# A change to a kernel

A Trainium2 kernel in raw Bass. Each change is traced through the code before it is run; then its result is given, and at the end why.

## The inputs

The reference program's inputs, by name, type and shape:

~~~text
x: float32 [4, 256, 128]
ctx_1024: float32 [4, 64, 128]
g_xattn: float32 [2]
g_ffn: float32 [2]
L0_xattn_Wq: float32 [128, 128]
L0_xattn_bq: float32 [128]
L0_xattn_Wk: float32 [128, 128]
L0_xattn_bk: float32 [128]
L0_xattn_Wv: float32 [128, 128]
L0_xattn_bv: float32 [128]
L0_ffn_router_w: float32 [8, 128]
L0_ffn_w1: float32 [8, 256, 128]
L0_ffn_w2: float32 [8, 128, 256]
L1_xattn_Wq: float32 [128, 128]
L1_xattn_bq: float32 [128]
L1_xattn_Wk: float32 [128, 128]
L1_xattn_bk: float32 [128]
L1_xattn_Wv: float32 [128, 128]
L1_xattn_bv: float32 [128]
L1_xattn_Wp: float32 [128, 128]
L1_xattn_bp: float32 [128]
L1_ffn_w_gate: float32 [384, 128]
L1_ffn_w_up: float32 [384, 128]
L1_ffn_w_down: float32 [128, 384]
~~~

## The kernel

This version passes the check below. Parts that the changes do not touch are left out, as marked.

~~~python
import numpy as np
D = 128
BATCH, SEQ, CTX = 4, 256, 64
TOKENS = BATCH * SEQ
HALVES = 2
HT = TOKENS // HALVES
TILES = HT // D
BPH = BATCH // HALVES
TPB = SEQ // D
EXPERTS = 8
FC = 2
HEADS, HD = 16, 8
INTER = 384
IC = INTER // D
QBLOCK = 32
NBLK = D // QBLOCK
LN_EPS = 1e-5
QMAX = 32767.0
WQMAX = 7.0
QMIN_SCALE = 1e-12
SIG_STEPS = 65536.0
ROUND = 1.5 * 2.0 ** 23
MAGIC = float(0x5F3759DF)
RS = 0.375 ** 0.5
PA = {"wq": 0, "wkT": 128, "wvT": 256, "ctxT": 384, "rwT": 640, "bq": 648, "bk": 649}
PA_COLS = 650
PB = {"wqT": 0, "wkT": 128, "wvT": 256, "wpT": 384}
PB_COLS = 512
ROW = {"bv0": 0, "bq1": 128, "bk1": 256, "bv1": 384, "bp1": 512, "g": 640}
ROW_COLS = 644
G_XATTN0, G_XATTN1, G_FFN0, G_FFN1 = 0, 1, 2, 3
def build(nc, x, packa, packb, rows, experts, lpbq, gates, out):
# ... lines 33 to 37 left out
    ACT = mybir.ActivationFunctionType
    ALU = mybir.AluOpType
    X = mybir.AxisListType.X
    ctx = ExitStack()
    with ctx:
        def sb(name, shape, dt=f32):
            return ctx.enter_context(nc.sbuf_tensor(name, shape, dt))
        def sem(name):
            return ctx.enter_context(nc.semaphore(name))
        bank = [ctx.enter_context(nc.psum_tensor(f"bank{i}", [128, 512], f32)) for i in range(8)]
# ... lines 48 to 57 left out
        def A(name, n):
            return pa[:, PA[name]:PA[name] + n]
        def B(name):
            return pb[:, PB[name]:PB[name] + D]
        def R(name, n=D):
            return row[0:1, ROW[name]:ROW[name] + n]
        ident = sb("ident", [128, 128])
# ... lines 65 to 70 left out
        number = sb("number", [128, EXPERTS])
        neg_half = sb("neg_half", [128, TILES])
        kT = sb("kT", [128, BATCH * CTX])
        wqk = sb("wqk", [128, BATCH * CTX])
        v0 = sb("v0", [128, HALVES, D])
        k1 = sb("k1", [128, HALVES, D])
# ... lines 77 to 81 left out
        NUM, DEN = D, 2 * HEADS
        kv = sb("kv", [128, BATCH, NUM + DEN])
        tg = sb("tg", [128, 4])
# ... lines 85 to 89 left out
        xn = sb("xn", [128, 8, D])
        xT = sb("xT", [128, TOKENS])
        xhi = sb("xhi", [128, TOKENS], f32r)
        xlo = sb("xlo", [128, TOKENS], f32r)
# ... lines 94 to 101 left out
        NT = HALVES * TILES
        lg_ = sb("lg", [128, NT, EXPERTS])
        best_ = sb("best", [128, NT, EXPERTS])
        place_ = sb("place", [128, NT, EXPERTS], mybir.dt.uint32)
        top1_ = sb("top1", [128, NT, EXPERTS])
        top2_ = sb("top2", [128, NT, EXPERTS])
        gate_ = sb("gate", [128, NT, EXPERTS])
# ... lines 109 to 113 left out
        NB = 4
# ... lines 115 to 122 left out
        w_hi, w_lo = buffers(we_hi, 0, EXPERTS), buffers(we_lo, 0, EXPERTS)
        def raw(e):
            return wexp[:, e * 512:(e + 1) * 512]
        ge, hm = buffers(hidden, 0, NB), buffers(hidden, NB, NB)
        yT = xT
        y0 = sb("y0", [128, TOKENS])
        qe, qn, qmax, inv, qeT, ao, aoT = [], [], [], [], [], [], []
        q_exp, q_soft = sb("q_exp", [128, TOKENS]), sb("q_soft", [128, TOKENS])
        gate_rows = (q_exp, q_soft)
        first_gate = xn[:, :, :].rearrange("p t d -> p (t d)")
        for h in range(HALVES):
            qe.append(q_exp[:, h * HT:(h + 1) * HT])
            qn.append(q_soft[:, h * HT:(h + 1) * HT])
# ... lines 136 to 139 left out
            aoT.append(hidden[:, (4 + h) * 512:(5 + h) * 512])
        x4 = sb("x4", [128, 8, D])
        x4T = sb("x4T", [128, TOKENS])
        wb_max = sb("wb_max", [128, 3 * IC * NBLK])
        wb_s = sb("wb_s", [128, 3 * IC * NBLK])
        wb_r = sb("wb_r", [128, 3 * IC * NBLK])
        wb_i = sb("wb_i", [128, 3 * IC, D])
# ... lines 147 to 166 left out
        STG = ("x", "g", "u", "p", "o")
# ... lines 168 to 186 left out
        pa_in, pb_in, row_in, lpbq_in, out_done = map(
            sem, ("pa_in", "pb_in", "row_in", "lpbq_in", "out_done"))
        const_ready, const_late, number_ready, pool_step = map(
            sem, ("const_ready", "const_late", "number_ready", "pool_step"))
        dve_step, zero_ready, ident_ready = map(sem, ("dve_step", "zero_ready", "ident_ready"))
        kT_mm, kT_ready, v0_mm, v0_ready, g_mm, tg_ready = map(
            sem, ("kT_mm", "kT_ready", "v0_mm", "v0_ready", "g_mm", "tg_ready"))
        wqk_mm, wqk_ready, kv1_mm, k1_ready, k1_soft = map(
            sem, ("wqk_mm", "wqk_ready", "kv1_mm", "k1_ready", "k1_soft"))
# ... lines 196 to 200 left out
        xhi_ready, xlo_ready, rw_ready, lg_mm, lg_read, dm_ready, ex_ready = map(
            sem, ("xhi_ready", "xlo_ready", "rw_ready", "lg_mm", "lg_read", "dm_ready", "ex_ready"))
        gate_ready, gateT_mm = map(sem, ("gate_ready", "gateT_mm"))
        gateT_ready = [sem(f"gateT_ready{h}") for h in range(HALVES)]
        gates_out = [sem(f"gates_out{h}") for h in range(HALVES)]
        third_in = [sem(f"third_in{h}") for h in range(HALVES)]
        first_rows_mm = sem("first_rows_mm")
        rows_in = [sem(f"rows_in{odd}") for odd in range(2)]
        first_in, second_rows, y0_gated = map(sem, ("first_in", "second_rows", "y0_gated"))
        we_high, we_split, z_ready = map(sem, ("we_high", "we_split", "z_ready"))
        gelu_done, gated, hi_done, lo_done, y_done = map(
            sem, ("gelu_done", "gated", "hi_done", "lo_done", "y_done"))
# ... lines 213 to 228 left out
            sem, ("dn_mm", "res_ready", "nx_high", "ohi_dve", "scale_ready"))
        UNITS = EXPERTS * HALVES * FC
        FIRST = HALVES * FC
        NATIVE = (0, 1, EXPERTS - 1)
        Z_ORDER = [0, 1, 4, 5, 2, 3] + list(range(6, UNITS))
        def split(e):
            return e not in NATIVE
        def z_count(u):
            return Z_ORDER.index(u) + 1
        def split_count(u):
            return sum(split(k // FIRST) for k in range(u + 1))
        def slot_user(u):
            return max((k for k in range(u % NB, u, NB) if split(k // FIRST)), default=None)
        DVE_TILES = {1: 2, 2: 4, 3: 2, 4: 2, 5: 2, 6: 2, 7: 2, 8: 2}
# ... lines 243 to 246 left out
        def half(t, h):
            return t[:, h * HT:(h + 1) * HT]
# ... lines 249 to 254 left out
        def _(sp):
# ... lines 256 to 264 left out
            for h in range(HALVES):
                sp.wait_ge(gateT_ready[h], 1)
                sp.dma_start(half(gates, h), half(gateT, h)).then_inc(gates_out[h], 16)
                sp.wait_ge(gates_out[h], 16)
                sp.dma_start(half(gate_rows[0], h), half(gates, h)[2:3, :].broadcast_to([128, HT]))\
                    .then_inc(third_in[h], 16)
            for e in range(3, EXPERTS):
                sp.wait_ge(gated, (e - 2) * HALVES * FC)
                sp.dma_start(gate_rows[e % 2][:, :], gates[e:e + 1, :].broadcast_to([128, TOKENS]))\
                    .then_inc(rows_in[e % 2], 16)
                if e == 3:
                    sp.dma_start(first_gate, gates[0:1, :].broadcast_to([128, TOKENS])).then_inc(first_in, 16)
            for h in range(HALVES):
                sp.wait_ge(res_ready, h + 1)
                sp.dma_start(half(out, h), half(res, h)).then_inc(out_done, 16)
            sp.wait_ge(out_done, 16 * HALVES)
        @block.gpsimd
        def _(pool):
            steps = [0]
            def step(ins):
                steps[0] += 1
                ins.then_inc(pool_step, 1)
                return steps[0]
            def link(ins):
                pool.wait_ge(pool_step, step(ins))
# ... lines 290 to 363 left out
        def _(act):
            def evac(dst, src, ready, n, done):
                act.wait_ge(ready, n)
                act.activation(dst, src, ACT.Copy).then_inc(done, 1)
            def normalise(src, n):
                h = (n - 1) % HALVES
                if n > 2:
                    act.wait_ge(xT_mm, n - 2)
                act.wait_ge(shift_ready, n)
                for t in range(DVE_TILES[n], TILES):
                    last = act.activation(xn[:, h * TILES + t, :], src[:, h * TILES + t, :], ACT.Identity,
                                          bias=shift[:, h, t:t + 1], scale=rstd[:, h, t:t + 1])
                last.then_inc(xn_act, 1)
            def high_weights(e):
                cols = slice(0, 512 if split(e) else 256)
                act.wait_ge(exp_in[2 * e // EXPERTS], 16)
                act.activation(w_hi[e][:, cols], raw(e)[:, cols], ACT.Copy).then_inc(we_high, 1)
            act.dma_start(row[:, :], rows).then_inc(row_in, 16)
            act.wait_ge(g_mm, 1)
            act.activation(tg[:, :], bank[2][:, 0:4], ACT.Tanh).then_inc(tg_ready, 1)
            act.wait_ge(kT_mm, 1)
            act.activation(kT[:, :], bank[0][:, 0:256], ACT.Identity, bias=A("bk", 1)).then_inc(kT_ready, 1)
            normalise(xin, 1)
            act.wait_ge(wqk_mm, 1)
            act.activation(wqk[:, :], bank[5][:, 0:256], ACT.Copy).then_inc(wqk_ready, 1)
            evac(half(xT, 0), bank[6][:, :], xT_mm, 1, xT_ready)
            evac(v0[:, :, :].rearrange("p b d -> p (b d)"), bank[3][:, 0:256], v0_mm, 1, v0_ready)
            evac(k1[:, :, :].rearrange("p b d -> p (b d)"), bank[2][:, 0:256], kv1_mm, 1, k1_ready)
            def exp_scores(h):
                act.wait_ge(s_sub, h + 1)
                act.activation(sc[:, h, :, :], sc[:, h, :, :], ACT.Exp).then_inc(pr_ready, 1)
            def prob_columns(h):
                evac(prT[:, h, :, :].rearrange("p t d -> p (t d)"), bank[3][:, (1 - h) * 256:(2 - h) * 256],
                     prT_mm, h + 1, prT_ready)
            exp_scores(0)
            prob_columns(0)
            evac(half(xT, 1), bank[7][:, :], xT_mm, 2, xT_ready)
            for e in range(4):
                high_weights(e)
            evac(v1[:, :, 0:D], bank[2][:, 256:512].rearrange("p (h d) -> p h d", d=D), kv1_mm, 2, k1_ready)
            exp_scores(1)
            normalise(x2, 3)
            prob_columns(1)
            act.wait_ge(k1_soft, 1)
            act.activation(k1e[:, :, :], k1[:, :, :], ACT.Exp).then_inc(k1_soft, 1)
            evac(half(xhi, 0), bank[0][:, :], xT_mm, 3, xhi_ready)
            act.activation(table_load[:, 0:1], row[0:1, 0:1], ACT.Gelu)
            def gelu(u):
                act.wait_ge(z_ready, z_count(u))
                if FIRST <= u < 2 * FIRST:
                    act.wait_ge(y_done, u - NB + 1)
                elif u >= 2 * FIRST:
                    act.wait_ge(gated, u - NB - FIRST + 1)
                act.activation(ge[u % NB][:, :], bank[4 + u % NB][:, :], ACT.Gelu).then_inc(gelu_done, 1)
            def high(u):
                act.wait_ge(gated, u - FIRST + 1)
                if slot_user(u) is not None:
                    act.wait_ge(y_done, slot_user(u) + 1)
                act.activation(h_hi[u % NB][:, :], hm[u % NB][:, :], ACT.Copy).then_inc(hi_done, 1)
            def gate_tanh(h):
                act.wait_ge(dm_ready, h + 1)
                act.activation(ex_[:, h, :], g2_[:, h, :], ACT.Tanh, scale=0.5).then_inc(ex_ready, 1)
            def gate_columns(h):
                act.wait_ge(gateT_mm, h + 1)
                act.activation(half(gateT, h), bank[2 + h][0:EXPERTS, :], ACT.Copy).then_inc(gateT_ready[h], 1)
            def second_gate(h):
                act.wait_ge(first_rows_mm, h + 1)
                act.activation(half(gate_rows[1], h), bank[2 + h][:, :], ACT.Copy).then_inc(second_rows, 1)
            def weight_columns(c):
                act.wait_ge(wT_mm, c + 1)
                src = bank[c % 2][:, 0:IC * D].rearrange("p (c d) -> p c d", d=D)
                k = slice(IC * c, IC * c + IC)
                act.activation(wT_hi[:, k, :], src, ACT.Copy)
                act.activation(wT[:, k, :], src, ACT.Copy).then_inc(wT_ready, 1)
            gelu(0)
            gelu(1)
            gate_tanh(0)
            normalise(x2, 4)
            gelu(4)
            evac(half(xhi, 1), bank[1][:, :], xT_mm, 4, xhi_ready)
            second_gate(0)
            gelu(5)
            high_weights(4)
            gelu(2)
            gelu(3)
            high_weights(5)
            gate_columns(0)
            gate_tanh(1)
            high_weights(6)
            gelu(6)
            second_gate(1)
            gate_columns(1)
            high_weights(7)
            gelu(7)
            gelu(8)
            gelu(9)
            for u in range(2 * FIRST, UNITS):
                if split(u // FIRST):
                    high(u)
                if u + 2 < UNITS:
                    gelu(u + 2)
                if u in (23, 25, 27):
                    weight_columns((u - 23) // 2)
            act.activation(table_load[:, 1:2], row[0:1, 0:1], ACT.Exp)
            for k in range(BPH):
                evac(kv_raw[:, k, :, :].rearrange("p h d -> p (h d)"), bank[2 + k][:, 0:HALVES * (D + 1)],
# ... lines 470 to 518 left out
        def _(dve):
            steps = [0]
            def step(ins):
                steps[0] += 1
                ins.then_inc(dve_step, 1)
                return steps[0]
            def link(ins):
                dve.wait_ge(dve_step, step(ins))
# ... lines 527 to 598 left out
            def add_attention(h):
# ... lines 600 to 604 left out
                                                    in0=bank[4 + 2 * h + b][:, k * D:(k + 1) * D],
                                                    scalar=ssum[:, h, slot:slot + 1],
                                                    in1=xin[:, h * TILES + t, :], op0=ALU.mult, op1=ALU.add)
                link(last)
            def low_tokens(h):
                dve.wait_ge(xhi_ready, h + 1)
                dve.tensor_tensor(half(xlo, h), bank[h][:, :], half(xhi, h).bitcast(f32), ALU.subtract)\
                    .then_inc(xlo_ready, 1)
            def router_tiles(h):
                return (tiles(t, h) for t in (lg_, best_, place_, top1_, top2_, gate_))
            wide_gates = [128, TILES, EXPERTS]
            def over(t):
                return t.broadcast_to(wide_gates)
            def top_two(h):
                lg, best, place, top1, top2, gate = router_tiles(h)
                order = number[:, :].unsqueeze(1).broadcast_to(wide_gates)
                dve.wait_ge(number_ready, 1)
                dve.wait_ge(lg_mm, h + 1)
                dve.tensor_copy(lg, bank[2 + h][:, 0:TILES * EXPERTS].rearrange("p (t e) -> p t e", e=EXPERTS))\
                    .then_inc(lg_read, 1)
                dve.wait_ge(lg_read, h + 1)
                for t in range(TILES):
                    n = step(dve.max(best[:, t, :], lg[:, t, :]))
                dve.wait_ge(dve_step, n)
                dve.tensor_tensor(g2_[:, h, :], best[:, :, 1], best[:, :, 0], ALU.subtract).then_inc(dm_ready, 1)
                for t in range(TILES):
                    n = step(dve.max_index(place[:, t, :], best[:, t, :], lg[:, t, :]))
                dve.wait_ge(dve_step, n)
                step(dve.tensor_tensor(top1, order, over(place[:, :, 0:1]), ALU.is_equal))
                return step(dve.tensor_tensor(top2, order, over(place[:, :, 1:2]), ALU.is_equal))
# ... lines 635 to 654 left out
            def keys_sum():
                dve.wait_ge(k1_soft, 2)
                step(dve.tensor_reduce(k1sum[:, :], keys_by_head(k1e), X, ALU.add))
            def keys_softmax(n):
                dve.wait_ge(dve_step, n)
                link(dve.reciprocal(k1max[:, :], k1sum[:, :]))
                dve.tensor_tensor(keys_by_head(k1), keys_by_head(k1e),
                                  k1max[:, :].unsqueeze(2).broadcast_to(kwide), ALU.mult).then_inc(k1_soft, 1)
# ... lines 663 to 683 left out
            low_tokens(0)
            add_attention(1)
            statistics(x2, 1)
            n = top_two(0)
            normalise(x2, 4)
            gates_of(0, n)
            low_tokens(1)
            def gate_unit(u):
                e, h = u // FIRST, (u // FC) % HALVES
                dve.wait_ge(gelu_done, u + 1)
                if e == 1:
                    dve.wait_ge(second_rows, h + 1)
                elif e == 2:
                    dve.wait_ge(third_in[h], 16)
                elif u % FIRST == 0:
                    dve.wait_ge(rows_in[e % 2], 16 * ((e - 1) // 2))
                if u >= 2 * FIRST:
                    if split(e - 1):
                        dve.wait_ge(hi_done, split_count(u - NB))
                    else:
                        dve.wait_ge(y_done, u - NB + 1)
                dve.tensor_tensor(hm[u % NB][:, :], ge[u % NB][:, :], half(gate_rows[e % 2], h), ALU.mult)\
                    .then_inc(gated, 1)
            def low(u):
                dve.wait_ge(hi_done, split_count(u))
                if slot_user(u) is not None:
                    dve.wait_ge(y_done, slot_user(u) + 1)
                dve.tensor_tensor(h_lo[u % NB][:, :], hm[u % NB][:, :], h_hi[u % NB][:, :].bitcast(f32),
                                  ALU.subtract).then_inc(lo_done, 1)
            def first_expert(h):
                dve.wait_ge(first_in, 16)
                dve.wait_ge(y_done, FIRST)
                dve.tensor_tensor(half(y0, h), bank[h][:, :], half(first_gate, h), ALU.mult).then_inc(y0_gated, 1)
            gate_unit(4)
            gate_unit(5)
            n = top_two(1)
            gates_of(1, n)
            keys_sum()
            keys_softmax(steps[0])
            for u in range(5, UNITS):
                if u + 1 < UNITS:
                    gate_unit(u + 1)
                if split(u // FIRST):
                    low(u)
                if u == 7:
                    weight_scales()
                elif u == 12:
                    weight_rounds()
                elif u == 15:
                    weight_values()
                elif u in (18, 19):
                    first_expert(u - 18)
            def experts_sum(h):
                dve.wait_ge(y_done, UNITS - 2 * (HALVES - 1 - h))
                dve.wait_ge(y0_gated, h + 1)
                dve.tensor_tensor(half(yT, h), bank[2 + h][:, :], half(y0, h), ALU.add).then_inc(yT_ready, 1)
            experts_sum(0)
            experts_sum(1)
# ... lines 742 to 933 left out
        def _(pe):
            mm = pe.matmul
            def keep_warm(b, n):
                for _ in range(n):
                    mm(bank[b][:, 0:256], zero16[:, 0:128], zero16[:, 0:256], start=True, stop=True)
            WARM_XN = {5: (7, 0), 6: (7, 0), 7: (1, 4), 8: (1, 20)}
# ... lines 940 to 953 left out
            def three(dst, whi, wlo, xh, xl, start, stop, low_ready=None):
                mm(dst, whi, xh, start=start, stop=False)
                mm(dst, wlo, xh, start=False, stop=False)
                if low_ready:
                    pe.wait_ge(*low_ready)
                return mm(dst, whi, xl, start=False, stop=stop)
# ... lines 960 to 963 left out
            def context_rows(dst, w, bias):
                mm(dst, ones[0:1, 0:128], bias.unsqueeze(1).broadcast_to([1, HALVES, D]), start=True, stop=False)
                for h in range(HALVES):
                    last = mm(dst[:, h * D:(h + 1) * D], A("ctxT", 256)[:, h * 128:(h + 1) * 128], w,
                              start=False, stop=(h == HALVES - 1))
                return last
            def score_bias(h):
                b = slice(h * BPH * CTX, (h + 1) * BPH * CTX)
                mm(bank[h][:, 0:TILES * CTX], A("bq", 1).broadcast_to([128, 128]),
                   kT[:, b].unsqueeze(1).broadcast_to([128, TPB, BPH * CTX]), start=True, stop=False)
# ... lines 974 to 982 left out
            def prob_columns(h):
                pe.wait_ge(pr_ready, h + 1)
                for k in range(TPB):
                    at = (1 - h) * 256 + k * D
                    last = pe.transpose(bank[3][:, at:at + D],
                                        sc[:, h, k * BPH:(k + 1) * BPH, :].rearrange("p b c -> p (b c)"),
                                        ident[:, :])
                last.then_inc(prT_mm, 1)
            def attend(h):
                pe.wait_ge(prT_ready, h + 1)
                for k in range(TPB):
                    for b in range(BPH):
                        rows_ = slice(b * CTX, (b + 1) * CTX)
                        last = mm(bank[4 + 2 * h + b][:, k * D:(k + 1) * D], prT[rows_, h, k, :], v0[rows_, h, :],
                                  start=True, stop=True)
                last.then_inc(pv_mm, 1)
            pe.wait_ge(zero_ready, 1)
            keep_warm(7, 9)
            pe.wait_ge(const_ready, 1)
            pe.wait_ge(row_in, 16)
            mm(bank[2][:, 0:4], ones[0:1, 0:128], R("g", 4), start=True, stop=True).then_inc(g_mm, 1)
            keep_warm(7, 9)
            pe.wait_ge(pa_in, 16)
            mm(bank[0][:, 0:256], A("wkT", D), A("ctxT", 256), start=True, stop=True).then_inc(kT_mm, 1)
            context_rows(bank[3][:, 0:256], A("wvT", D), R("bv0")).then_inc(v0_mm, 1)
            pe.wait_ge(kT_ready, 1)
            mm(bank[5][:, 0:256], A("wq", D), kT[:, :], start=True, stop=True).then_inc(wqk_mm, 1)
            keep_warm(7, 5)
            pe.wait_ge(ident_ready, 4)
            normalised(bank[6], 1)
            score_bias(0)
            keep_warm(7, 3)
            pe.wait_ge(wqk_ready, 1)
            score_products(0)
            pe.wait_ge(pb_in, 16)
            pe.wait_ge(tg_ready, 1)
            context_rows(bank[2][:, 0:256], B("wkT"), R("bk1")).then_inc(kv1_mm, 1)
            keep_warm(7, 5)
            pe.wait_ge(v0_ready, 1)
            prob_columns(0)
            normalised(bank[7], 2)
            score_bias(1)
            attend(0)
            keep_warm(6, 2)
            score_products(1)
            context_rows(bank[2][:, 256:512], B("wvT"), R("bv1")).then_inc(kv1_mm, 1)
            keep_warm(6, 12)
            prob_columns(1)
            normalised(bank[0], 3)
            attend(1)
            keep_warm(1, 4)
            def logits(h):
                pe.wait_ge(xlo_ready, h + 1)
                for t in range(TILES):
                    k = slice(h * HT + t * D, h * HT + (t + 1) * D)
                    at = t * EXPERTS
                    last = three(bank[2 + h][:, at:at + EXPERTS], xhi[:, k], xlo[:, k], rw_hi[:, :], rw_lo[:, :],
                                 True, True)
                    if t < TILES - 1:
                        keep_warm(1, 2 - h)
                last.then_inc(lg_mm, 1)
            def z_unit(u):
                e, h, c = u // FIRST, (u // FC) % HALVES, u % FC
                if u % FIRST == 0:
                    pe.wait_ge(we_split, e + 1)
                if u >= NB:
                    pe.wait_ge(gelu_done, z_count(u - NB))
                k = slice(c * D, (c + 1) * D)
                three(bank[4 + u % NB][:, :], w_hi[e][:, k], w_lo[e][:, k], half(xhi, h), half(xlo, h),
                      True, True).then_inc(z_ready, 1)
            def first_pair(h):
                pe.wait_ge(we_split, 1)
                pe.wait_ge(xhi_ready, h + 1)
                for u in range(FC * h, FC * h + FC):
                    k = slice(u % FC * D, (u % FC + 1) * D)
                    mm(bank[4 + u][:, :], w_hi[0][:, k], half(xhi, h), start=True, stop=False)
                    mm(bank[4 + u][:, :], w_lo[0][:, k], half(xhi, h), start=False, stop=False)
                pe.wait_ge(xlo_ready, h + 1)
                for u in range(FC * h, FC * h + FC):
                    k = slice(u % FC * D, (u % FC + 1) * D)
                    mm(bank[4 + u][:, :], w_hi[0][:, k], half(xlo, h), start=False, stop=True).then_inc(z_ready, 1)
            def y_first(u):
                h, c = (u // FC) % HALVES, u % FC
                k = slice(256 + c * D, 256 + (c + 1) * D)
                pe.wait_ge(gelu_done, z_count(u))
                mm(bank[h][:, :], raw(0)[:, k], ge[u % NB][:, :], start=c == 0, stop=c == FC - 1).then_inc(y_done, 1)
            def y_unit(u):
                e, h, c = u // FIRST, (u // FC) % HALVES, u % FC
                k = slice(256 + c * D, 256 + (c + 1) * D)
                start, stop = e == 1 and c == 0, e == EXPERTS - 1 and c == FC - 1
                if split(e):
                    pe.wait_ge(hi_done, split_count(u))
                    last = three(bank[2 + h][:, :], w_hi[e][:, k], w_lo[e][:, k], h_hi[u % NB][:, :],
                                 h_lo[u % NB][:, :], start, stop, (lo_done, split_count(u)))
                else:
                    pe.wait_ge(gated, u - FIRST + 1)
                    if e == 1:
                        pe.wait_ge(gateT_ready[h], 1)
                    last = mm(bank[2 + h][:, :], raw(e)[:, k], hm[u % NB][:, :], start=start, stop=stop)
                last.then_inc(y_done, 1)
            def weight_columns(c):
                pe.wait_ge(wb_ready, 1)
                pe.wait_ge(y0_gated, HALVES)
                if c >= 2:
                    pe.wait_ge(wT_ready, c - 1)
                for k in range(IC):
                    last = pe.transpose(bank[c % 2][:, k * D:(k + 1) * D], wb_i[:, IC * c + k, :], ident[:, :])
                last.then_inc(wT_mm, 1)
# ... lines 1091 to 1094 left out
                                        ident[:, :])
                last.then_inc(yN_mm, 1)
            def gate_columns(h):
                pe.wait_ge(second_rows, h + 1)
                for t in range(TILES):
                    last = pe.transpose(bank[2 + h][0:EXPERTS, t * D:(t + 1) * D], gate_[:, h * TILES + t, :],
                                        ident[:, :])
                last.then_inc(gateT_mm, 1)
            def second_gate(h):
                pe.wait_ge(lg_read, h + 1)
                pe.wait_ge(gate_ready, h + 1)
                for t in range(TILES):
                    last = mm(bank[2 + h][:, t * D:(t + 1) * D],
                              gate_[:, h * TILES + t, 1:2].broadcast_to([128, 128]), ident[:, :],
                              start=True, stop=True)
                last.then_inc(first_rows_mm, 1)
            pe.wait_ge(exp_in[0], 16)
            first_pair(0)
            pe.wait_ge(rw_ready, 1)
            pe.wait_ge(k1_ready, 2)
            logits(0)
            y_first(0)
            y_first(1)
            z_unit(4)
            z_unit(5)
            normalised(bank[1], 4)
            second_gate(0)
            first_pair(1)
            logits(1)
            gate_columns(0)
            y_first(2)
            y_first(3)
            z_unit(6)
            second_gate(1)
            gate_columns(1)
            z_unit(7)
            for u in range(FIRST, UNITS):
                if u == UNITS - 1:
                    experts_to_tokens(0)
                y_unit(u)
                if u + NB < UNITS:
                    z_unit(u + NB)
                if u in (22, 24, 26):
                    weight_columns((u - 22) // 2)
            def key_products():
                pe.wait_ge(k1_soft, 3)
                for k in range(BPH):
# ... lines 1142 to 1229 left out
def kernel(**inputs):
# ... lines 1231 to 1251 left out
    args = [nc.dram_tensor(k, v.shape, _mybir.dt.from_np(v.dtype), kind="ExternalInput").ap()
            for k, v in arrays.items()]
    out = nc.dram_tensor("out", (D, TOKENS), _mybir.dt.float32, kind="ExternalOutput").ap()
    gates = nc.dram_tensor("gates", (EXPERTS, TOKENS), _mybir.dt.float32).ap()
# ... lines 1256 to 1259 left out
~~~

## The check

Each version is built for the chip and then run in the instruction-level simulator with its race detector on. The run must end, and the outputs must be finite and agree with the reference within bounds. A version can fail by a data race, a semaphore race, a deadlock, NaN or inf, wrong values, a read of memory that it has not written, or a refusal by the build. The simulator fills memory that was never written with NaN and refuses most reads of bytes that still belong to an earlier tile.

## Change 1, to the kernel above

~~~diff
--- before.py
+++ after.py
@@ -129,7 +129,6 @@
         qe, qn, qmax, inv, qeT, ao, aoT = [], [], [], [], [], [], []
         q_exp, q_soft = sb("q_exp", [128, TOKENS]), sb("q_soft", [128, TOKENS])
         gate_rows = (q_exp, q_soft)
-        first_gate = xn[:, :, :].rearrange("p t d -> p (t d)")
         for h in range(HALVES):
             qe.append(q_exp[:, h * HT:(h + 1) * HT])
             qn.append(q_soft[:, h * HT:(h + 1) * HT])
@@ -140,6 +139,8 @@
             aoT.append(hidden[:, (4 + h) * 512:(5 + h) * 512])
         x4 = sb("x4", [128, 8, D])
         x4T = sb("x4T", [128, TOKENS])
+        late_rows = [t[:, :, :].rearrange("p t d -> p (t d)") for t in (xn, x4)]
+        y1 = x4T
         wb_max = sb("wb_max", [128, 3 * IC * NBLK])
         wb_s = sb("wb_s", [128, 3 * IC * NBLK])
         wb_r = sb("wb_r", [128, 3 * IC * NBLK])
@@ -204,9 +205,9 @@
         gateT_ready = [sem(f"gateT_ready{h}") for h in range(HALVES)]
         gates_out = [sem(f"gates_out{h}") for h in range(HALVES)]
         third_in = [sem(f"third_in{h}") for h in range(HALVES)]
-        first_rows_mm = sem("first_rows_mm")
+        late_in = [sem(f"late_in{e}") for e in range(2)]
+        pv_read, y0_ready, late_gated = map(sem, ("pv_read", "y0_ready", "late_gated"))
         rows_in = [sem(f"rows_in{odd}") for odd in range(2)]
-        first_in, second_rows, y0_gated = map(sem, ("first_in", "second_rows", "y0_gated"))
         we_high, we_split, z_ready = map(sem, ("we_high", "we_split", "z_ready"))
         gelu_done, gated, hi_done, lo_done, y_done = map(
             sem, ("gelu_done", "gated", "hi_done", "lo_done", "y_done"))
@@ -229,12 +230,14 @@
             sem, ("dn_mm", "res_ready", "nx_high", "ohi_dve", "scale_ready"))
         UNITS = EXPERTS * HALVES * FC
         FIRST = HALVES * FC
+        LATE = 2
+        GATED = LATE * FIRST
         NATIVE = (0, 1, EXPERTS - 1)
-        Z_ORDER = [0, 1, 4, 5, 2, 3] + list(range(6, UNITS))
+        ORDER = [0, 1, 4, 5, 2, 3] + list(range(6, UNITS))
         def split(e):
             return e not in NATIVE
-        def z_count(u):
-            return Z_ORDER.index(u) + 1
+        def place_of(u):
+            return ORDER.index(u)
         def split_count(u):
             return sum(split(k // FIRST) for k in range(u + 1))
         def slot_user(u):
@@ -269,11 +272,14 @@
                 sp.dma_start(half(gate_rows[0], h), half(gates, h)[2:3, :].broadcast_to([128, HT]))\
                     .then_inc(third_in[h], 16)
             for e in range(3, EXPERTS):
-                sp.wait_ge(gated, (e - 2) * HALVES * FC)
+                if e >= 4:
+                    sp.wait_ge(gated, (e - 3) * HALVES * FC)
                 sp.dma_start(gate_rows[e % 2][:, :], gates[e:e + 1, :].broadcast_to([128, TOKENS]))\
                     .then_inc(rows_in[e % 2], 16)
                 if e == 3:
-                    sp.dma_start(first_gate, gates[0:1, :].broadcast_to([128, TOKENS])).then_inc(first_in, 16)
+                    for k in range(LATE):
+                        sp.dma_start(late_rows[k], gates[k:k + 1, :].broadcast_to([128, TOKENS]))\
+                            .then_inc(late_in[k], 16)
             for h in range(HALVES):
                 sp.wait_ge(res_ready, h + 1)
                 sp.dma_start(half(out, h), half(res, h)).then_inc(out_done, 16)
@@ -379,16 +385,15 @@
                 act.wait_ge(exp_in[2 * e // EXPERTS], 16)
                 act.activation(w_hi[e][:, cols], raw(e)[:, cols], ACT.Copy).then_inc(we_high, 1)
             act.dma_start(row[:, :], rows).then_inc(row_in, 16)
-            act.wait_ge(g_mm, 1)
-            act.activation(tg[:, :], bank[2][:, 0:4], ACT.Tanh).then_inc(tg_ready, 1)
             act.wait_ge(kT_mm, 1)
             act.activation(kT[:, :], bank[0][:, 0:256], ACT.Identity, bias=A("bk", 1)).then_inc(kT_ready, 1)
             normalise(xin, 1)
             act.wait_ge(wqk_mm, 1)
             act.activation(wqk[:, :], bank[5][:, 0:256], ACT.Copy).then_inc(wqk_ready, 1)
             evac(half(xT, 0), bank[6][:, :], xT_mm, 1, xT_ready)
+            act.wait_ge(g_mm, 1)
+            act.activation(tg[:, :], bank[2][:, 0:4], ACT.Tanh).then_inc(tg_ready, 1)
             evac(v0[:, :, :].rearrange("p b d -> p (b d)"), bank[3][:, 0:256], v0_mm, 1, v0_ready)
-            evac(k1[:, :, :].rearrange("p b d -> p (b d)"), bank[2][:, 0:256], kv1_mm, 1, k1_ready)
             def exp_scores(h):
                 act.wait_ge(s_sub, h + 1)
                 act.activation(sc[:, h, :, :], sc[:, h, :, :], ACT.Exp).then_inc(pr_ready, 1)
@@ -398,8 +403,10 @@
             exp_scores(0)
             prob_columns(0)
             evac(half(xT, 1), bank[7][:, :], xT_mm, 2, xT_ready)
-            for e in range(4):
+            for e in range(2):
                 high_weights(e)
+            evac(k1[:, :, :].rearrange("p b d -> p (b d)"), bank[2][:, 0:256], kv1_mm, 1, k1_ready)
+            high_weights(2)
             evac(v1[:, :, 0:D], bank[2][:, 256:512].rearrange("p (h d) -> p h d", d=D), kv1_mm, 2, k1_ready)
             exp_scores(1)
             normalise(x2, 3)
@@ -409,14 +416,15 @@
             evac(half(xhi, 0), bank[0][:, :], xT_mm, 3, xhi_ready)
             act.activation(table_load[:, 0:1], row[0:1, 0:1], ACT.Gelu)
             def gelu(u):
-                act.wait_ge(z_ready, z_count(u))
-                if FIRST <= u < 2 * FIRST:
-                    act.wait_ge(y_done, u - NB + 1)
-                elif u >= 2 * FIRST:
-                    act.wait_ge(gated, u - NB - FIRST + 1)
-                act.activation(ge[u % NB][:, :], bank[4 + u % NB][:, :], ACT.Gelu).then_inc(gelu_done, 1)
+                p = place_of(u)
+                act.wait_ge(z_ready, p + 1)
+                if NB <= p < GATED + NB:
+                    act.wait_ge(y_done, p - NB + 1)
+                elif p >= GATED + NB:
+                    act.wait_ge(gated, p - NB - GATED + 1)
+                act.activation(ge[p % NB][:, :], bank[4 + p % NB][:, :], ACT.Gelu).then_inc(gelu_done, 1)
             def high(u):
-                act.wait_ge(gated, u - FIRST + 1)
+                act.wait_ge(gated, u - GATED + 1)
                 if slot_user(u) is not None:
                     act.wait_ge(y_done, slot_user(u) + 1)
                 act.activation(h_hi[u % NB][:, :], hm[u % NB][:, :], ACT.Copy).then_inc(hi_done, 1)
@@ -426,9 +434,8 @@
             def gate_columns(h):
                 act.wait_ge(gateT_mm, h + 1)
                 act.activation(half(gateT, h), bank[2 + h][0:EXPERTS, :], ACT.Copy).then_inc(gateT_ready[h], 1)
-            def second_gate(h):
-                act.wait_ge(first_rows_mm, h + 1)
-                act.activation(half(gate_rows[1], h), bank[2 + h][:, :], ACT.Copy).then_inc(second_rows, 1)
+            def first_expert(h):
+                evac(half(y0, h), bank[h][:, :], y_done, place_of(FC * h + FC - 1) + 1, y0_ready)
             def weight_columns(c):
                 act.wait_ge(wT_mm, c + 1)
                 src = bank[c % 2][:, 0:IC * D].rearrange("p (c d) -> p c d", d=D)
@@ -437,33 +444,36 @@
                 act.activation(wT[:, k, :], src, ACT.Copy).then_inc(wT_ready, 1)
             gelu(0)
             gelu(1)
+            gelu(4)
+            gelu(5)
             gate_tanh(0)
             normalise(x2, 4)
-            gelu(4)
+            first_expert(0)
             evac(half(xhi, 1), bank[1][:, :], xT_mm, 4, xhi_ready)
-            second_gate(0)
-            gelu(5)
-            high_weights(4)
+            high_weights(3)
             gelu(2)
             gelu(3)
-            high_weights(5)
             gate_columns(0)
+            high_weights(4)
             gate_tanh(1)
-            high_weights(6)
             gelu(6)
-            second_gate(1)
+            gelu(7)
+            first_expert(1)
             gate_columns(1)
-            high_weights(7)
-            gelu(7)
             gelu(8)
             gelu(9)
-            for u in range(2 * FIRST, UNITS):
+            high_weights(5)
+            gelu(10)
+            high_weights(6)
+            gelu(11)
+            high_weights(7)
+            for u in range(GATED, UNITS):
                 if split(u // FIRST):
                     high(u)
-                if u + 2 < UNITS:
+                if 2 * FIRST <= u - 2 and u + 2 < UNITS:
                     gelu(u + 2)
-                if u in (23, 25, 27):
-                    weight_columns((u - 23) // 2)
+                if u in (26, 29, 30):
+                    weight_columns({26: 0, 29: 1, 30: 2}[u])
             act.activation(table_load[:, 1:2], row[0:1, 0:1], ACT.Exp)
             for k in range(BPH):
                 evac(kv_raw[:, k, :, :].rearrange("p h d -> p (h d)"), bank[2 + k][:, 0:HALVES * (D + 1)],
@@ -605,7 +615,8 @@
                                                     in0=bank[4 + 2 * h + b][:, k * D:(k + 1) * D],
                                                     scalar=ssum[:, h, slot:slot + 1],
                                                     in1=xin[:, h * TILES + t, :], op0=ALU.mult, op1=ALU.add)
-                link(last)
+                last.then_inc(pv_read, 1)
+                dve.wait_ge(pv_read, h + 1)
             def low_tokens(h):
                 dve.wait_ge(xhi_ready, h + 1)
                 dve.tensor_tensor(half(xlo, h), bank[h][:, :], half(xhi, h).bitcast(f32), ALU.subtract)\
@@ -615,10 +626,8 @@
             wide_gates = [128, TILES, EXPERTS]
             def over(t):
                 return t.broadcast_to(wide_gates)
-            def top_two(h):
+            def top_values(h):
                 lg, best, place, top1, top2, gate = router_tiles(h)
-                order = number[:, :].unsqueeze(1).broadcast_to(wide_gates)
-                dve.wait_ge(number_ready, 1)
                 dve.wait_ge(lg_mm, h + 1)
                 dve.tensor_copy(lg, bank[2 + h][:, 0:TILES * EXPERTS].rearrange("p (t e) -> p t e", e=EXPERTS))\
                     .then_inc(lg_read, 1)
@@ -627,6 +636,10 @@
                     n = step(dve.max(best[:, t, :], lg[:, t, :]))
                 dve.wait_ge(dve_step, n)
                 dve.tensor_tensor(g2_[:, h, :], best[:, :, 1], best[:, :, 0], ALU.subtract).then_inc(dm_ready, 1)
+            def top_places(h):
+                lg, best, place, top1, top2, gate = router_tiles(h)
+                order = number[:, :].unsqueeze(1).broadcast_to(wide_gates)
+                dve.wait_ge(number_ready, 1)
                 for t in range(TILES):
                     n = step(dve.max_index(place[:, t, :], best[:, t, :], lg[:, t, :]))
                 dve.wait_ge(dve_step, n)
@@ -684,24 +697,23 @@
             low_tokens(0)
             add_attention(1)
             statistics(x2, 1)
-            n = top_two(0)
+            top_values(0)
             normalise(x2, 4)
-            gates_of(0, n)
+            gates_of(0, top_places(0))
             low_tokens(1)
+            keys_sum()
+            keys_softmax(steps[0])
+            top_values(1)
+            gates_of(1, top_places(1))
             def gate_unit(u):
                 e, h = u // FIRST, (u // FC) % HALVES
                 dve.wait_ge(gelu_done, u + 1)
-                if e == 1:
-                    dve.wait_ge(second_rows, h + 1)
-                elif e == 2:
+                if e == 2:
                     dve.wait_ge(third_in[h], 16)
                 elif u % FIRST == 0:
                     dve.wait_ge(rows_in[e % 2], 16 * ((e - 1) // 2))
-                if u >= 2 * FIRST:
-                    if split(e - 1):
-                        dve.wait_ge(hi_done, split_count(u - NB))
-                    else:
-                        dve.wait_ge(y_done, u - NB + 1)
+                if u >= GATED + NB:
+                    dve.wait_ge(hi_done, split_count(u - NB))
                 dve.tensor_tensor(hm[u % NB][:, :], ge[u % NB][:, :], half(gate_rows[e % 2], h), ALU.mult)\
                     .then_inc(gated, 1)
             def low(u):
@@ -710,32 +722,39 @@
                     dve.wait_ge(y_done, slot_user(u) + 1)
                 dve.tensor_tensor(h_lo[u % NB][:, :], hm[u % NB][:, :], h_hi[u % NB][:, :].bitcast(f32),
                                   ALU.subtract).then_inc(lo_done, 1)
-            def first_expert(h):
-                dve.wait_ge(first_in, 16)
-                dve.wait_ge(y_done, FIRST)
-                dve.tensor_tensor(half(y0, h), bank[h][:, :], half(first_gate, h), ALU.mult).then_inc(y0_gated, 1)
-            gate_unit(4)
-            gate_unit(5)
-            n = top_two(1)
-            gates_of(1, n)
-            keys_sum()
-            keys_softmax(steps[0])
-            for u in range(5, UNITS):
+            def late_gate(k, h):
+                dve.wait_ge(late_in[k], 16)
+                if k == 0:
+                    dve.wait_ge(y0_ready, h + 1)
+                    dve.tensor_tensor(half(y0, h), half(y0, h), half(late_rows[0], h), ALU.mult).then_inc(late_gated, 1)
+                else:
+                    dve.wait_ge(y_done, GATED)
+                    dve.tensor_tensor(half(y1, h), bank[h][:, :], half(late_rows[1], h), ALU.mult)\
+                        .then_inc(late_gated, 1)
+            def late_sum(h):
+                dve.wait_ge(late_gated, LATE * HALVES)
+                dve.tensor_tensor(half(y0, h), half(y0, h), half(y1, h), ALU.add).then_inc(late_gated, 1)
+            gate_unit(GATED)
+            for u in range(GATED, UNITS):
                 if u + 1 < UNITS:
                     gate_unit(u + 1)
                 if split(u // FIRST):
                     low(u)
-                if u == 7:
+                if u == 10:
                     weight_scales()
-                elif u == 12:
+                elif u == 13:
                     weight_rounds()
-                elif u == 15:
+                elif u == 16:
                     weight_values()
                 elif u in (18, 19):
-                    first_expert(u - 18)
+                    late_gate(1, u - 18)
+                elif u in (21, 22):
+                    late_gate(0, u - 21)
+                elif u in (25, 27):
+                    late_sum((u - 25) // 2)
             def experts_sum(h):
                 dve.wait_ge(y_done, UNITS - 2 * (HALVES - 1 - h))
-                dve.wait_ge(y0_gated, h + 1)
+                dve.wait_ge(late_gated, LATE * HALVES + h + 1)
                 dve.tensor_tensor(half(yT, h), bank[2 + h][:, :], half(y0, h), ALU.add).then_inc(yT_ready, 1)
             experts_sum(0)
             experts_sum(1)
@@ -997,41 +1016,59 @@
                                   start=True, stop=True)
                 last.then_inc(pv_mm, 1)
             pe.wait_ge(zero_ready, 1)
-            keep_warm(7, 9)
+            keep_warm(7, 19)
+            pe.wait_ge(pa_in, 16)
+            mm(bank[0][:, 0:256], A("wkT", D), A("ctxT", 256), start=True, stop=True).then_inc(kT_mm, 1)
+            keep_warm(7, 5)
+            pe.wait_ge(kT_ready, 1)
+            mm(bank[5][:, 0:256], A("wq", D), kT[:, :], start=True, stop=True).then_inc(wqk_mm, 1)
+            keep_warm(7, 6)
+            pe.wait_ge(ident_ready, 4)
+            normalised(bank[6], 1)
             pe.wait_ge(const_ready, 1)
             pe.wait_ge(row_in, 16)
             mm(bank[2][:, 0:4], ones[0:1, 0:128], R("g", 4), start=True, stop=True).then_inc(g_mm, 1)
-            keep_warm(7, 9)
-            pe.wait_ge(pa_in, 16)
-            mm(bank[0][:, 0:256], A("wkT", D), A("ctxT", 256), start=True, stop=True).then_inc(kT_mm, 1)
-            context_rows(bank[3][:, 0:256], A("wvT", D), R("bv0")).then_inc(v0_mm, 1)
-            pe.wait_ge(kT_ready, 1)
-            mm(bank[5][:, 0:256], A("wq", D), kT[:, :], start=True, stop=True).then_inc(wqk_mm, 1)
-            keep_warm(7, 5)
-            pe.wait_ge(ident_ready, 4)
-            normalised(bank[6], 1)
             score_bias(0)
-            keep_warm(7, 3)
+            keep_warm(7, 2)
             pe.wait_ge(wqk_ready, 1)
             score_products(0)
-            pe.wait_ge(pb_in, 16)
-            pe.wait_ge(tg_ready, 1)
-            context_rows(bank[2][:, 0:256], B("wkT"), R("bk1")).then_inc(kv1_mm, 1)
-            keep_warm(7, 5)
+            context_rows(bank[3][:, 0:256], A("wvT", D), R("bv0")).then_inc(v0_mm, 1)
+            keep_warm(7, 6)
             pe.wait_ge(v0_ready, 1)
             prob_columns(0)
             normalised(bank[7], 2)
             score_bias(1)
             attend(0)
-            keep_warm(6, 2)
             score_products(1)
+            pe.wait_ge(pb_in, 16)
+            pe.wait_ge(tg_ready, 1)
+            context_rows(bank[2][:, 0:256], B("wkT"), R("bk1")).then_inc(kv1_mm, 1)
             context_rows(bank[2][:, 256:512], B("wvT"), R("bv1")).then_inc(kv1_mm, 1)
-            keep_warm(6, 12)
+            keep_warm(6, 6)
             prob_columns(1)
             normalised(bank[0], 3)
             attend(1)
             keep_warm(1, 4)
-            def logits(h):
+            def z_passes(u, which):
+                e, h, c = u // FIRST, (u // FC) % HALVES, u % FC
+                p = place_of(u)
+                out_ = bank[4 + p % NB][:, :]
+                k = slice(c * D, (c + 1) * D)
+                for n in which:
+                    if n == 0:
+                        pe.wait_ge(xhi_ready, h + 1)
+                        pe.wait_ge(we_split, e + 1)
+                        if p >= NB:
+                            pe.wait_ge(gelu_done, p - NB + 1)
+                        mm(out_, w_hi[e][:, k], half(xhi, h), start=True, stop=False)
+                    elif n == 1:
+                        mm(out_, w_lo[e][:, k], half(xhi, h), start=False, stop=False)
+                    else:
+                        pe.wait_ge(xlo_ready, h + 1)
+                        mm(out_, w_hi[e][:, k], half(xlo, h), start=False, stop=True).then_inc(z_ready, 1)
+            def z_unit(u):
+                z_passes(u, (0, 1, 2))
+            def logits(h, beside):
                 pe.wait_ge(xlo_ready, h + 1)
                 for t in range(TILES):
                     k = slice(h * HT + t * D, h * HT + (t + 1) * D)
@@ -1039,50 +1076,39 @@
                     last = three(bank[2 + h][:, at:at + EXPERTS], xhi[:, k], xlo[:, k], rw_hi[:, :], rw_lo[:, :],
                                  True, True)
                     if t < TILES - 1:
-                        keep_warm(1, 2 - h)
+                        z_passes(beside[t // 2], (0, 1) if t % 2 == 0 else (2,))
                 last.then_inc(lg_mm, 1)
-            def z_unit(u):
+                z_passes(beside[1], (2,))
+            def first_pair(h):
+                for u in (FC * h, FC * h + 1):
+                    z_passes(u, (0, 1))
+                for u in (FC * h, FC * h + 1):
+                    z_passes(u, (2,))
+            def y_first(u):
                 e, h, c = u // FIRST, (u // FC) % HALVES, u % FC
-                if u % FIRST == 0:
-                    pe.wait_ge(we_split, e + 1)
-                if u >= NB:
-                    pe.wait_ge(gelu_done, z_count(u - NB))
-                k = slice(c * D, (c + 1) * D)
-                three(bank[4 + u % NB][:, :], w_hi[e][:, k], w_lo[e][:, k], half(xhi, h), half(xlo, h),
-                      True, True).then_inc(z_ready, 1)
-            def first_pair(h):
-                pe.wait_ge(we_split, 1)
-                pe.wait_ge(xhi_ready, h + 1)
-                for u in range(FC * h, FC * h + FC):
-                    k = slice(u % FC * D, (u % FC + 1) * D)
-                    mm(bank[4 + u][:, :], w_hi[0][:, k], half(xhi, h), start=True, stop=False)
-                    mm(bank[4 + u][:, :], w_lo[0][:, k], half(xhi, h), start=False, stop=False)
-                pe.wait_ge(xlo_ready, h + 1)
-                for u in range(FC * h, FC * h + FC):
-                    k = slice(u % FC * D, (u % FC + 1) * D)
-                    mm(bank[4 + u][:, :], w_hi[0][:, k], half(xlo, h), start=False, stop=True).then_inc(z_ready, 1)
-            def y_first(u):
-                h, c = (u // FC) % HALVES, u % FC
                 k = slice(256 + c * D, 256 + (c + 1) * D)
-                pe.wait_ge(gelu_done, z_count(u))
-                mm(bank[h][:, :], raw(0)[:, k], ge[u % NB][:, :], start=c == 0, stop=c == FC - 1).then_inc(y_done, 1)
+                p = place_of(u)
+                pe.wait_ge(gelu_done, p + 1)
+                if e > 0 and c == 0:
+                    pe.wait_ge(y0_ready, h + 1)
+                mm(bank[h][:, :], raw(e)[:, k], ge[p % NB][:, :], start=c == 0, stop=c == FC - 1).then_inc(y_done, 1)
             def y_unit(u):
                 e, h, c = u // FIRST, (u // FC) % HALVES, u % FC
                 k = slice(256 + c * D, 256 + (c + 1) * D)
-                start, stop = e == 1 and c == 0, e == EXPERTS - 1 and c == FC - 1
+                start, stop = e == LATE and c == 0, e == EXPERTS - 1 and c == FC - 1
+                if start:
+                    pe.wait_ge(gateT_ready[h], 1)
                 if split(e):
                     pe.wait_ge(hi_done, split_count(u))
                     last = three(bank[2 + h][:, :], w_hi[e][:, k], w_lo[e][:, k], h_hi[u % NB][:, :],
                                  h_lo[u % NB][:, :], start, stop, (lo_done, split_count(u)))
                 else:
-                    pe.wait_ge(gated, u - FIRST + 1)
-                    if e == 1:
-                        pe.wait_ge(gateT_ready[h], 1)
+                    pe.wait_ge(gated, u - GATED + 1)
                     last = mm(bank[2 + h][:, :], raw(e)[:, k], hm[u % NB][:, :], start=start, stop=stop)
                 last.then_inc(y_done, 1)
             def weight_columns(c):
                 pe.wait_ge(wb_ready, 1)
-                pe.wait_ge(y0_gated, HALVES)
+                pe.wait_ge(late_gated, HALVES)
                 if c >= 2:
                     pe.wait_ge(wT_ready, c - 1)
                 for k in range(IC):
@@ -1095,47 +1121,43 @@
                                         ident[:, :])
                 last.then_inc(yN_mm, 1)
             def gate_columns(h):
-                pe.wait_ge(second_rows, h + 1)
+                pe.wait_ge(lg_read, h + 1)
+                pe.wait_ge(gate_ready, h + 1)
                 for t in range(TILES):
                     last = pe.transpose(bank[2 + h][0:EXPERTS, t * D:(t + 1) * D], gate_[:, h * TILES + t, :],
                                         ident[:, :])
                 last.then_inc(gateT_mm, 1)
-            def second_gate(h):
-                pe.wait_ge(lg_read, h + 1)
-                pe.wait_ge(gate_ready, h + 1)
-                for t in range(TILES):
-                    last = mm(bank[2 + h][:, t * D:(t + 1) * D],
-                              gate_[:, h * TILES + t, 1:2].broadcast_to([128, 128]), ident[:, :],
-                              start=True, stop=True)
-                last.then_inc(first_rows_mm, 1)
             pe.wait_ge(exp_in[0], 16)
             first_pair(0)
             pe.wait_ge(rw_ready, 1)
             pe.wait_ge(k1_ready, 2)
-            logits(0)
+            pe.wait_ge(pv_read, HALVES)
+            logits(0, (4, 5))
             y_first(0)
             y_first(1)
-            z_unit(4)
-            z_unit(5)
             normalised(bank[1], 4)
-            second_gate(0)
+            y_first(4)
+            y_first(5)
+            gate_columns(0)
             first_pair(1)
-            logits(1)
-            gate_columns(0)
+            logits(1, (6, 7))
             y_first(2)
             y_first(3)
-            z_unit(6)
-            second_gate(1)
+            z_unit(8)
             gate_columns(1)
-            z_unit(7)
-            for u in range(FIRST, UNITS):
+            z_unit(9)
+            y_first(6)
+            y_first(7)
+            z_unit(10)
+            z_unit(11)
+            for u in range(GATED, UNITS):
                 if u == UNITS - 1:
                     experts_to_tokens(0)
                 y_unit(u)
                 if u + NB < UNITS:
                     z_unit(u + NB)
-                if u in (22, 24, 26):
-                    weight_columns((u - 22) // 2)
+                if u in (25, 28, 29):
+                    weight_columns({25: 0, 28: 1, 29: 2}[u])
             def key_products():
                 pe.wait_ge(k1_soft, 3)
                 for k in range(BPH):
~~~

### Trace

1. The diff in order.
 - Aliases: `first_gate` becomes `late_rows` (xn, x4), and `y1 = x4T`.
 - Semaphores: `late_in`, `pv_read`, `y0_ready` and `late_gated` replace `first_rows_mm`, `first_in`, `second_rows` and `y0_gated`.
 - Constants: `LATE` 2, `GATED` 8, and `place_of`.
 - SP: no `gated` wait at e=3; two late row loads.
 - ACT prologue: the `tg`, `k1` and `high_weights` evacuations move.
 - ACT experts: slots are taken by place; `first_expert` moves here, with a new order and a new loop.
 - DVE: `pv_read` replaces a link; `top_two` is split; gating starts at unit 8; `late_gate` and `late_sum` are added.
 - PE prologue: `g`, `v0` and both `kv1` groups move.
 - PE experts: `z_passes`, `y_first` for experts 0 and 1, banks 0/1 reused, no `second_gate`, `weight_columns` later.

2. Is any slot count wrong with places? PE raises `z_ready` for units 0,1 (`first_pair(0)`), 4,5 (inside `logits(0)`), 2,3, 6,7, 8 and so on, which is ORDER. `y_done` rises for 0,1,4,5,2,3,6,7. `gelu(4)` has p=2, bank 6, `z_ready` 3, no slot wait. `gelu(2)` has p=4 and waits `y_done` 1, the reader of ge[0]. `gelu(11)` waits `y_done` 8. `gelu(12)` waits `gated` 1, and unit 8 is the first gated. The last, p=31, waits `gated` 20, which is unit 27 on slot 3. The counts agree.

3. Are the z banks free? Banks 4 and 5 held attention half 0. `z_passes(0, (0,1))` waits `xhi_ready` 1, which follows `normalise(x2, 3)` and so the values `add_attention(0)` made. Banks 6 and 7 held half 1; `pe.wait_ge(pv_read, HALVES)` stands before `logits(0, (4, 5))`. `logits` runs t=0 passes 0,1 of unit 4; t=1 pass 2; t=2 passes 0,1 of unit 5; then pass 2 after the loop. The open groups lie in different banks from bank 2, so no start flag clears another open group's bits.

4. Banks 0 and 1: `y_first(0)` overwrites bank 0 after `gelu_done` 1, which follows pass 2 and so `xlo_ready` 1, the last reader. `y_first(4)` restarts bank 0 after `y0_ready` 1. `first_expert(0)` waits `y_done` 2. For bank 1, `first_expert(1)` waits `y_done` 6 and `y_first(6)` waits `y0_ready` 2. Those orders close.

5. Could the new queue orders deadlock? ACT runs gelu 0,1,4,5, `gate_tanh(0)`, `normalise`, `first_expert(0)`, xhi. PE runs `y_first(0)`, `y_first(1)`, `normalised(bank[1], 4)`, `y_first(4)`. The `y_done` 2 needed by ACT precedes PE's own wait. Later `gate_tanh(1)` needs `dm_ready` 2, from `lg_mm` 2, which needs only gelus 0,1,4,5 and `xlo_ready` 2. ACT then does gelu 6,7, `first_expert(1)`, `gate_columns(1)`; PE's `y_first(6)` needs `y0_ready` 2, already behind `y_done` 6. No cycle shows in the printed lines.

6. SP at e=3 drops its wait. Is xn still being read by PE? The load follows `gates_out[1]`, hence `gateT_ready[1]`, hence `gateT_mm` 2, issued by PE after its transposes of xn. The Trainium skill states that matmuls start and complete in program order, so the xn reads are over. Row buffer 1 has no earlier reader in the printed expert code. At e=4 the wait is `gated` 4, all of expert 2; at e=7 it is 16, all of expert 5. `rows_in` targets are 16, 16, 32, 32, 48, matching the loads.

7. Late arithmetic: at u=18,19 `late_gate(1, h)` waits `y_done` 8 and makes `late_gated` 2, which frees banks 0/1 for `weight_columns`. At u=21,22 it reaches 4; `late_sum` waits 4 and makes 5 and 6; `experts_sum(h)` waits 5, 6. y0 is written by ACT before its in-place product, and y1 by DVE before the sum. The late uses of x4 and x4T lie in omitted lines.

8. Late loop: PE `weight_columns` at 25, 28, 29 pairs with ACT at 26, 29, 30. PE c=2 waits `wT_ready` 1, given at ACT 26. ACT at 26 first issues `gelu(28)`, whose z was issued at PE 24. ACT at 29 issues `gelu(31)` from PE 27. This proceeds. `gate_unit(12)` waits `hi_done` 1 and the last, unit 31, `split_count(27)` = 20; expert 2 to 6 give 20 highs.

9. PE prologue. kT uses bank 0 after `pa_in`; `score_bias(0)` reuses bank 0 after `kT_ready`. `g_mm` now follows `normalised(bank[6], 1)`, and ACT reads bank 2 for `tg` after its xT evacuation, so that order matches. `v0` goes to bank 3 and `prob_columns(0)` waits `v0_ready`. Whether omitted DVE or Pool lines wait on `tg_ready` early cannot be seen.

10. Bank 2 with the two `kv1` groups. PE now has:
`context_rows(bank[2][:, 0:256], B("wkT"), R("bk1")).then_inc(kv1_mm, 1)`
`context_rows(bank[2][:, 256:512], B("wvT"), R("bv1")).then_inc(kv1_mm, 1)`
with nothing between. ACT has `evac(k1..., bank[2][:, 0:256], kv1_mm, 1, k1_ready)`, which may start at count 1. Does anything hold the second group until that read is over, or the read until the second group ends? The only waits before the pair are `pb_in` and `tg_ready`, and the `k1_ready` wait stands far later, before `logits`. The evacuation's threshold is 1, not 2.

11. Do disjoint columns excuse it? Bank 2 columns 0..255 and 256..511 are one 2 KiB bank on all four quadrants. The Trainium skill's PSUM page says a TensorE write and a ScalarE access to one bank and quadrant collide even at different addresses, and that guarding must go by bank.

12. Did the old code have an ordering here? The second group stood after `score_products(1)`, while ACT evacuated k1 before `exp_scores(0)` and thus before the `prT_ready` 1 that `attend(0)` waits on. As `attend(0)` preceded the second group on PE, the read was finished. The change moves the first group past `attend(0)` and the evacuation past `prob_columns(0)`, so that chain is gone.

13. Does timing hide it? ACT runs two `high_weights` copies first, so in one schedule PE may be done with both groups. That is no semaphore order; only a checker that looks at actual overlap would let it through.

14. Forecast: the counts and queue orders hold, and the late gating is closed by `late_gated`. The one fault visible in printed lines is the unordered ACT read of bank 2 against PE's second `kv1` group. A bank conflict reported as a race is the likeliest outcome, with a pass possible if the accesses do not overlap in time.

Verdict before the run: it fails with a data race (chance of passing: 42 in 100).

### Result

The version failed with a data race.

~~~text
PsumBankConflict: PSUM bank conflict (core 0): Activation READ(bank2) and the earlier PE WRITE(bank2) both use PSUM bank 2, partitions 0-31, and nothing orders them: the earlier instruction is PE instruction #72 and engine Activation is only synchronized with PE instructions through #71.
Prior Instruction I-1259 :  PE Matmult out=[dt.float32@bank2_set+256:[[512, 128], [1, 256]]] in=[dt.float32@row_set+384:[[644, 1], [0, 2], [1, 128]], dt.float32@ones_set:[[256, 1], [1, 128]]] start_tensor_calc=True stop_tensor_calc=False tile_size=(32, 128) tile_position=(0, 0) 
Current Instruction I-210 : ACT Activation wait:S[kv1_mm]>=1 out=[dt.float32@k1_set:[[256, 128], [1, 256]]] in=[dt.float32@bank2_set:[[512, 128], [1, 256]], 0, 1, 0] func=ActivationFunctionType.Copy  update:S[k1_ready]++1
~~~

## Trying a fix

Steps 10 to 12 found this fault. The current instruction is the `k1` evacuation, which waits `kv1_mm` 1. PE #72 belongs to the second `context_rows` group: it writes `bank2_set+256` from `row_set+384`, `bv1`. ACT is ordered only through #71, so its wait must be 2.

~~~diff
--- before.py
+++ after.py
@@ -406,5 +406,5 @@
             for e in range(2):
                 high_weights(e)
-            evac(k1[:, :, :].rearrange("p b d -> p (b d)"), bank[2][:, 0:256], kv1_mm, 1, k1_ready)
+            evac(k1[:, :, :].rearrange("p b d -> p (b d)"), bank[2][:, 0:256], kv1_mm, 2, k1_ready)
             high_weights(2)
             evac(v1[:, :, 0:D], bank[2][:, 256:512].rearrange("p (h d) -> p h d", d=D), kv1_mm, 2, k1_ready)
~~~

Both `kv1` groups now end before ACT reads bank 2, and the next PE write there, `logits(0)`, waits `k1_ready` 2. No wait stands between the two groups, so the higher count adds no deadlock, and the order of `k1_ready` stays. The remaining risk is a hidden second fault: the later `weight_columns` reads against `experts_to_tokens(0)`, or the new uses of `x4`, `x4T` and `q_soft`, whose other users are left out. Chance of passing: 77 in 100.

The patched version passed the check.

The run confirms that a count of 2 cures the fault; the patched version was not run on a chip. It gives up the overlap of the k1 read with the second group, which was never safe. "so its wait must be 2" is too strong: a PE wait for `k1_ready` 1 between the groups would also order them, though no run tested it. The hidden second fault that the forecast feared did not show.

## Why change 1 failed

The rule that decides the case is in the Trainium skill's PSUM page: accesses are kept apart by bank and quadrant, so disjoint columns do not help. Before the change ACT ran the k1 evacuation ahead of `prob_columns(0)`, and PE's `attend(0)` waited `prT_ready` 1 ahead of the second group. On a chip an overlap raises `PSUM_COLLISION` and mostly corrupts the read; whether these two would overlap in time was not run.

The trace in hindsight. The forecast was right. Steps 10 to 12 decided it, on printed lines.
False words:
Step 1, "both `kv1` groups move": only the first moves; the `bv1` line stays an unchanged line after `score_products(1)`.
Step 5, "which needs only gelus 0,1,4,5 and `xlo_ready` 2": PE's earlier waits for `y0_ready` 1 and `gate_ready` 1 also stand before `lg_mm` 2.
Step 10, "The only waits before the pair are `pb_in` and `tg_ready`": the `v0_ready` and `prT_ready` waits precede it too, though none protects the read.
Step 14, "a pass possible if the accesses do not overlap in time": the message judges by order, "nothing orders them".
The result settles what step 13 left open, which kind of check this is; it does not show that the two accesses overlapped in time. Steps 7 and 9 left omitted lines open; the patched version's pass suggests no fault there in the simulator.

To carry over. When a change moves matmul groups that share a PSUM bank and a quadrant, or the evacuations of that bank, check that each evacuation is ordered against every write there, for example by a wait or a chain of waits that puts the write before the read, or the read before the write. Disjoint columns give no protection.
